# The end of the fused attention pass: how the last group's row sums, scaling and output are issued on the Scalar and Vector engines

A Trainium2 kernel in raw Bass, reviewed for correctness before it was run.

## The reference

~~~python
import numpy as np
import jax
import jax.numpy as jnp
def _softmax(x, axis=-1):
    return jax.nn.softmax(x, axis=axis)
def _gelu(x):
    return jax.nn.gelu(x, approximate=True)
def _silu(x):
    return jax.nn.silu(x)
def _sigmoid(x):
    return jax.nn.sigmoid(x)
def _layernorm(x, axis=-1, eps=1e-5):
    m = jnp.mean(x, axis=axis, keepdims=True)
    v = jnp.var(x, axis=axis, keepdims=True)
    return (x - m) / jnp.sqrt(v + eps)
def _scatter_add(tgt, idx, src, axis=0):
    return tgt.at[idx].add(src)
def _segment_sum(src, seg, n):
    return jax.ops.segment_sum(src, seg, n)
kernel_name = 'mk_adj_preln_d4_adj_256_01d9a2'
def setup_inputs(seed: int = 0):
    np.random.seed(seed)
    _w = jnp.asarray
    def _rec_inputs():
        import jax
        import jax.numpy as jnp
        _gk = jax.random.key(seed)
        x = -0.0005207 + 1.001 * jax.random.normal(jax.random.fold_in(_gk, 1), (4096, 256), jnp.float32)
        _a = jax.random.bernoulli(jax.random.fold_in(_gk, 2), 0.0078125, (4096, 4096))
        adj = _a.astype(jnp.int32)
        return x, adj
    x, adj = _rec_inputs()
    def _L0_gnn_setup():
        import jax, jax.numpy as jnp
        import numpy as np
        N = 8192
        F_IN = 256
        F_OUT = 256
        S = 128
        D_INNER = 512
        def _ln(x, g, b, eps=1e-05):
            m = x.mean(-1, keepdims=True)
            v = ((x - m) ** 2).mean(-1, keepdims=True)
            return (x - m) / jnp.sqrt(v + eps) * g + b
        key = jax.random.key(seed)
        ks = jax.random.split(key, 20)
        s = 0.05
        d = {}
        d['h'] = jax.random.normal(ks[0], (N, F_IN), dtype=jnp.float32)
        d['adj'] = jax.random.randint(ks[1], (N, N), 0, 2, dtype=jnp.int32)
        d['W'] = jax.random.normal(ks[2], (F_IN, F_OUT), dtype=jnp.float32) * s
        d['a_src'] = jax.random.normal(ks[3], (F_OUT, 1), dtype=jnp.float32) * s
        d['a_dst'] = jax.random.normal(ks[4], (F_OUT, 1), dtype=jnp.float32) * s
        d['W_bcdt'] = jax.random.normal(ks[5], (F_OUT, 3 * S), dtype=jnp.float32) * s
        d['b_bcdt'] = jnp.zeros((3 * S,), jnp.float32)
        d['abp_w'] = jax.random.normal(ks[6], (S, F_OUT), dtype=jnp.float32) * s
        d['abp_b'] = jnp.zeros((F_OUT,), jnp.float32)
        d['cp_w'] = jax.random.normal(ks[7], (S, 1), dtype=jnp.float32) * s
        d['cp_b'] = jnp.zeros((1,), jnp.float32)
        d['W_hz'] = jax.random.normal(ks[8], (F_OUT, 2 * D_INNER), dtype=jnp.float32) * s
        d['b_hz'] = jnp.zeros((2 * D_INNER,), jnp.float32)
        d['out_w'] = jax.random.normal(ks[9], (D_INNER, F_OUT), dtype=jnp.float32) * s
        d['out_b'] = jnp.zeros((F_OUT,), jnp.float32)
        d['fe1_w'] = jax.random.normal(ks[10], (F_OUT, D_INNER), dtype=jnp.float32) * s
        d['fe1_b'] = jnp.zeros((D_INNER,), jnp.float32)
        d['fe_ln_g'] = jnp.ones((D_INNER,), jnp.float32)
        d['fe_ln_b'] = jnp.zeros((D_INNER,), jnp.float32)
        d['fe2_w'] = jax.random.normal(ks[11], (D_INNER, F_OUT), dtype=jnp.float32) * s
        d['fe2_b'] = jnp.zeros((F_OUT,), jnp.float32)
        d['A'] = jax.random.uniform(ks[12], (S,), minval=1.0, maxval=64.0, dtype=jnp.float32)
        d['D'] = jnp.ones((1,), jnp.float32)
        d['g1_w'] = jax.random.normal(ks[13], (2 * F_OUT, 2 * F_OUT), dtype=jnp.float32) * s
        d['g1_b'] = jnp.zeros((2 * F_OUT,), jnp.float32)
        d['g_ln_g'] = jnp.ones((2 * F_OUT,), jnp.float32)
        d['g_ln_b'] = jnp.zeros((2 * F_OUT,), jnp.float32)
        d['g2_w'] = jax.random.normal(ks[14], (2 * F_OUT, F_OUT), dtype=jnp.float32) * s
        d['g2_b'] = jnp.zeros((F_OUT,), jnp.float32)
        d['ln_g'] = jnp.ones((F_OUT,), jnp.float32)
        d['ln_b'] = jnp.zeros((F_OUT,), jnp.float32)
        return d
    _L0_gnn_all = _L0_gnn_setup()
    _L0_gnn_in = {k: v for k, v in _L0_gnn_all.items() if k in ('W', 'a_src', 'a_dst', 'W_bcdt', 'b_bcdt', 'abp_w', 'abp_b', 'cp_w', 'cp_b', 'W_hz', 'b_hz', 'out_w', 'out_b', 'fe1_w', 'fe1_b', 'fe_ln_g', 'fe_ln_b', 'fe2_w', 'fe2_b', 'A', 'D', 'g1_w', 'g1_b', 'g_ln_g', 'g_ln_b', 'g2_w', 'g2_b', 'ln_g', 'ln_b', )}
    del _L0_gnn_all
    def _L1_gnn_setup():
        import jax, jax.numpy as jnp
        import numpy as np
        N = 16384
        D = 256
        key = jax.random.key(seed)
        k1, k2, k3, k4 = jax.random.split(key, 4)
        x = jax.random.normal(k1, (N, D), dtype=jnp.float32)
        adj = jax.random.randint(k2, (N, N), 0, 2, dtype=jnp.int32)
        W = jax.random.normal(k3, (D, D), dtype=jnp.float32) * 0.05
        b = jax.random.normal(k4, (D,), dtype=jnp.float32) * 0.05
        return {'x': x, 'adj': adj, 'W': W, 'b': b}
    _L1_gnn_all = _L1_gnn_setup()
    _L1_gnn_in = {k: v for k, v in _L1_gnn_all.items() if k in ('W', 'b', )}
    del _L1_gnn_all
    def _L2_gnn_setup():
        import jax, jax.numpy as jnp
        import numpy as np
        N = 8192
        D = 256
        NEG_SLOPE = 0.01
        MASK_VAL = -1000000000000.0
        key = jax.random.key(seed)
        k1, k2, k3, k4 = jax.random.split(key, 4)
        x = jax.random.normal(k1, (N, D), dtype=jnp.float32)
        adj = jax.random.randint(k2, (N, N), 0, 2, dtype=jnp.int32)
        W = jax.random.normal(k3, (D, D), dtype=jnp.float32) * (1.0 / np.sqrt(D))
        a = jax.random.normal(k4, (2 * D, 1), dtype=jnp.float32) * (1.0 / np.sqrt(2 * D))
        return {'x': x, 'adj': adj, 'W': W, 'a': a}
    _L2_gnn_all = _L2_gnn_setup()
    _L2_gnn_in = {k: v for k, v in _L2_gnn_all.items() if k in ('W', 'a', )}
    del _L2_gnn_all
    def _L3_gnn_setup():
        import jax, jax.numpy as jnp
        import numpy as np
        N = 8192
        D_IN = 256
        D_HID = 256
        D_OUT = 256
        key = jax.random.key(seed)
        k_x, k_a, k_q, k_k, k_v = jax.random.split(key, 5)
        X = jax.random.normal(k_x, (N, D_IN), dtype=jnp.float32)
        A = jax.random.randint(k_a, (N, N), 0, 2, dtype=jnp.int32)
        A = A * (1 - jnp.eye(N, dtype=jnp.int32))
        Wq = jax.random.normal(k_q, (D_IN, D_HID), dtype=jnp.float32) / 10.0
        Wk = jax.random.normal(k_k, (D_IN, D_HID), dtype=jnp.float32) / 10.0
        Wv = jax.random.normal(k_v, (D_IN, D_OUT), dtype=jnp.float32) / 10.0
        return {'X': X, 'A': A, 'Wq': Wq, 'Wk': Wk, 'Wv': Wv}
    _L3_gnn_all = _L3_gnn_setup()
    _L3_gnn_in = {k: v for k, v in _L3_gnn_all.items() if k in ('Wq', 'Wk', 'Wv', )}
    del _L3_gnn_all
    return {
        "x": x,
        "adj": adj,
        "L0_gnn_W": _L0_gnn_in["W"],
        "L0_gnn_a_src": _L0_gnn_in["a_src"],
        "L0_gnn_a_dst": _L0_gnn_in["a_dst"],
        "L0_gnn_W_bcdt": _L0_gnn_in["W_bcdt"],
        "L0_gnn_b_bcdt": _L0_gnn_in["b_bcdt"],
        "L0_gnn_abp_w": _L0_gnn_in["abp_w"],
        "L0_gnn_abp_b": _L0_gnn_in["abp_b"],
        "L0_gnn_cp_w": _L0_gnn_in["cp_w"],
        "L0_gnn_cp_b": _L0_gnn_in["cp_b"],
        "L0_gnn_W_hz": _L0_gnn_in["W_hz"],
        "L0_gnn_b_hz": _L0_gnn_in["b_hz"],
        "L0_gnn_out_w": _L0_gnn_in["out_w"],
        "L0_gnn_out_b": _L0_gnn_in["out_b"],
        "L0_gnn_fe1_w": _L0_gnn_in["fe1_w"],
        "L0_gnn_fe1_b": _L0_gnn_in["fe1_b"],
        "L0_gnn_fe_ln_g": _L0_gnn_in["fe_ln_g"],
        "L0_gnn_fe_ln_b": _L0_gnn_in["fe_ln_b"],
        "L0_gnn_fe2_w": _L0_gnn_in["fe2_w"],
        "L0_gnn_fe2_b": _L0_gnn_in["fe2_b"],
        "L0_gnn_A": _L0_gnn_in["A"],
        "L0_gnn_D": _L0_gnn_in["D"],
        "L0_gnn_g1_w": _L0_gnn_in["g1_w"],
        "L0_gnn_g1_b": _L0_gnn_in["g1_b"],
        "L0_gnn_g_ln_g": _L0_gnn_in["g_ln_g"],
        "L0_gnn_g_ln_b": _L0_gnn_in["g_ln_b"],
        "L0_gnn_g2_w": _L0_gnn_in["g2_w"],
        "L0_gnn_g2_b": _L0_gnn_in["g2_b"],
        "L0_gnn_ln_g": _L0_gnn_in["ln_g"],
        "L0_gnn_ln_b": _L0_gnn_in["ln_b"],
        "L1_gnn_W": _L1_gnn_in["W"],
        "L1_gnn_b": _L1_gnn_in["b"],
        "L2_gnn_W": _L2_gnn_in["W"],
        "L2_gnn_a": _L2_gnn_in["a"],
        "L3_gnn_Wq": _L3_gnn_in["Wq"],
        "L3_gnn_Wk": _L3_gnn_in["Wk"],
        "L3_gnn_Wv": _L3_gnn_in["Wv"],
    }
def reference(x, adj, L0_gnn_W, L0_gnn_a_src, L0_gnn_a_dst, L0_gnn_W_bcdt, L0_gnn_b_bcdt, L0_gnn_abp_w, L0_gnn_abp_b, L0_gnn_cp_w, L0_gnn_cp_b, L0_gnn_W_hz, L0_gnn_b_hz, L0_gnn_out_w, L0_gnn_out_b, L0_gnn_fe1_w, L0_gnn_fe1_b, L0_gnn_fe_ln_g, L0_gnn_fe_ln_b, L0_gnn_fe2_w, L0_gnn_fe2_b, L0_gnn_A, L0_gnn_D, L0_gnn_g1_w, L0_gnn_g1_b, L0_gnn_g_ln_g, L0_gnn_g_ln_b, L0_gnn_g2_w, L0_gnn_g2_b, L0_gnn_ln_g, L0_gnn_ln_b, L1_gnn_W, L1_gnn_b, L2_gnn_W, L2_gnn_a, L3_gnn_Wq, L3_gnn_Wk, L3_gnn_Wv):
    import jax
    import jax.numpy as jnp
    def _L0_gnn_ref(h, adj, W, a_src, a_dst, W_bcdt, b_bcdt, abp_w, abp_b, cp_w, cp_b, W_hz, b_hz, out_w, out_b, fe1_w, fe1_b, fe_ln_g, fe_ln_b, fe2_w, fe2_b, A, D, g1_w, g1_b, g_ln_g, g_ln_b, g2_w, g2_b, ln_g, ln_b):
        import jax, jax.numpy as jnp
        import numpy as np
        N = 8192
        F_IN = 256
        F_OUT = 256
        S = 128
        D_INNER = 512
        def _ln(x, g, b, eps=1e-05):
            m = x.mean(-1, keepdims=True)
            v = ((x - m) ** 2).mean(-1, keepdims=True)
            return (x - m) / jnp.sqrt(v + eps) * g + b
        Wh = h @ W
        e = Wh @ a_src + (Wh @ a_dst).T
        e = jnp.where(e > 0, e, 0.2 * e)
        e = jnp.where(adj > 0, e, jnp.float32(-9000000000000000.0))
        attn = jax.nn.softmax(e, axis=1)
        h_attn = attn @ Wh
        h_enh = jax.nn.silu(_ln(Wh @ fe1_w + fe1_b, fe_ln_g, fe_ln_b)) @ fe2_w + fe2_b
        BCdt = Wh @ W_bcdt + b_bcdt
        B, C, dt = jnp.split(BCdt, 3, axis=1)
        Asm = jax.nn.softmax(dt + A[None, :], axis=1)
        ab = Asm * B @ abp_w + abp_b
        hs = Wh * ab
        hz = hs @ W_hz + b_hz
        h_part, z = jnp.split(hz, 2, axis=1)
        hs = (h_part * jax.nn.silu(z) + h_part * D) @ out_w + out_b
        c_proj = C @ cp_w + cp_b
        hs = hs * (1.0 + c_proj)
        comb = jnp.concatenate([h_attn, hs], axis=1)
        g = jax.nn.sigmoid(jax.nn.silu(_ln(comb @ g1_w + g1_b, g_ln_g, g_ln_b)) @ g2_w + g2_b)
        fused = g * h_attn + (1.0 - g) * hs + h_enh
        return _ln(fused, ln_g, ln_b)
    def _L1_gnn_ref(x, adj, W, b):
        import jax, jax.numpy as jnp
        import numpy as np
        N = 16384
        D = 256
        a = (adj == 1).astype(x.dtype)
        deg = jnp.sum(a, axis=1, keepdims=True)
        agg = jnp.einsum('ij,jf->if', a, x) / deg
        return agg @ W.T + b
    def _L2_gnn_ref(x, adj, W, a):
        import jax, jax.numpy as jnp
        import numpy as np
        N = 8192
        D = 256
        NEG_SLOPE = 0.01
        MASK_VAL = -1000000000000.0
        h = x @ W
        e_src = h @ a[:D, 0]
        e_dst = h @ a[D:, 0]
        e = e_src[:, None] + e_dst[None, :]
        e = jnp.where(e > 0, e, NEG_SLOPE * e)
        att_logits = jnp.where(adj > 0, e, MASK_VAL)
        attention = jax.nn.softmax(att_logits, axis=1)
        h_prime = attention @ h
        return jax.nn.elu(h_prime)
    def _L3_gnn_ref(X, A, Wq, Wk, Wv):
        import jax, jax.numpy as jnp
        import numpy as np
        N = 8192
        D_IN = 256
        D_HID = 256
        D_OUT = 256
        n = A.shape[0]
        Af = A.astype(X.dtype) + jnp.eye(n, dtype=X.dtype)
        Q = X @ Wq
        K = X @ Wk
        V = X @ Wv
        S = Q @ K.T
        mask = jnp.nan_to_num(-jnp.inf * (1.0 - Af), nan=0.0)
        P = jax.nn.softmax(S + mask, axis=1)
        return P @ V
    h = jnp.maximum(_layernorm(x, axis=-1), 0.0)
    x = x + _L0_gnn_ref(h, adj, L0_gnn_W, L0_gnn_a_src, L0_gnn_a_dst, L0_gnn_W_bcdt, L0_gnn_b_bcdt, L0_gnn_abp_w, L0_gnn_abp_b, L0_gnn_cp_w, L0_gnn_cp_b, L0_gnn_W_hz, L0_gnn_b_hz, L0_gnn_out_w, L0_gnn_out_b, L0_gnn_fe1_w, L0_gnn_fe1_b, L0_gnn_fe_ln_g, L0_gnn_fe_ln_b, L0_gnn_fe2_w, L0_gnn_fe2_b, L0_gnn_A, L0_gnn_D, L0_gnn_g1_w, L0_gnn_g1_b, L0_gnn_g_ln_g, L0_gnn_g_ln_b, L0_gnn_g2_w, L0_gnn_g2_b, L0_gnn_ln_g, L0_gnn_ln_b)
    h = jnp.maximum(_layernorm(x, axis=-1), 0.0)
    x = x + _L1_gnn_ref(h, adj, L1_gnn_W, L1_gnn_b)
    h = jnp.maximum(_layernorm(x, axis=-1), 0.0)
    x = x + _L2_gnn_ref(h, adj, L2_gnn_W, L2_gnn_a)
    h = jnp.maximum(_layernorm(x, axis=-1), 0.0)
    x = x + _L3_gnn_ref(h, adj, L3_gnn_Wq, L3_gnn_Wk, L3_gnn_Wv)
    return x
_drawn_inputs = setup_inputs
def setup_inputs(seed=0):
    import zlib
    import numpy as np
    out = dict(_drawn_inputs(seed))
    spreads = {'L0_gnn_b_bcdt': (0.0, 0.38),
     'L0_gnn_abp_b': (0.0, 0.278),
     'L0_gnn_b_hz': (0.0, 0.1),
     'L0_gnn_out_b': (0.0, 0.1),
     'L0_gnn_fe1_b': (0.0, 0.1),
     'L0_gnn_fe_ln_g': (1.0, 0.2),
     'L0_gnn_fe_ln_b': (0.0, 0.1),
     'L0_gnn_fe2_b': (0.0, 0.1),
     'L0_gnn_g1_b': (0.0, 0.287),
     'L0_gnn_g_ln_g': (1.0, 0.6),
     'L0_gnn_g_ln_b': (0.0, 0.8),
     'L0_gnn_g2_b': (0.0, 0.616),
     'L0_gnn_ln_g': (1.0, 0.2),
     'L0_gnn_ln_b': (0.0, 0.1)}
    factors = {'L0_gnn_a_src': 33.172, 'L0_gnn_abp_w': 8.0, 'L0_gnn_A': 8.0}
    for name, (base, spread) in spreads.items():
        noise = np.random.default_rng([zlib.crc32(name.encode()), seed]).standard_normal(out[name].shape)
        drawn = base * np.exp(spread * noise) if base else spread * noise
        out[name] = jnp.asarray(drawn.astype(out[name].dtype))
    for name, factor in factors.items():
        out[name] = (out[name] * factor).astype(out[name].dtype)
    return out
~~~

## The kernel before

This version failed with a data race:

~~~text
RaceCondition: Single-core race (core 0)
WRITE(rden_3) without proper synchronization with prior op WRITE(rden_3) which is DVE instruction #3150, but this WRITE is only synchronized with DVE instructions through #3149.
Prior Instruction I-12013 : DVE Reciprocal wait:S[rows_scaled]>=28 out=[dt.float32@rden_3_set:[[4, 128], [1, 4]]] in=[dt.float32@bank_set+2304:[[4096, 128], [512, 4]]]  update:S[sums_inverted]++1
Current Instruction I-12016 : DVE Reciprocal wait:S[rows_scaled]>=28 out=[dt.float32@rden_3_set:[[4, 128], [1, 4]]] in=[dt.float32@bank_set+2304:[[4096, 128], [512, 4]]]  update:S[sums_inverted]++1
~~~

Parts that the change does not touch are left out, as marked.

~~~python
import math
from contextlib import ExitStack
import concourse.bass as bass
from concourse import mybir
F32 = mybir.dt.float32
F16 = mybir.dt.float16
BF16 = mybir.dt.bfloat16
U8 = mybir.dt.uint8
I32 = mybir.dt.int32
ALU = mybir.AluOpType
ACT = mybir.ActivationFunctionType
AX_X = mybir.AxisListType.X
RMAX = bass.bass_isa.ReduceOp.max
ds = bass.ds
P = 128
N = 4096
D = 256
T = N // P
R = 4
G = T // R
GW = R * P
K = D // P
S = 128
H = 512
HK = H // P
VW = D + 2
EPS = 1e-5
BIG = 32768.0
PSCALE = 16384.0
START = 128
LIFT = 14.0 * math.log(2.0)
FAR = 2.0 ** 100
# ... lines 33 to 75 left out
def build(nc, a, out):
    where, sizes, bias_at, bias_n = layout()
    top = ExitStack()
    mask_d = nc.dram_tensor("mask_d", [G * P, T * GW], U8, kind="Internal").ap()
    x1_d, x2_d, x3_d = (nc.dram_tensor(n, [G * P, R * D], F32, kind="Internal").ap() for n in ("x1", "x2", "x3"))
    hs_d = nc.dram_tensor("hs_d", [G * P, R * D], F32, kind="Internal").ap()
    w_d = nc.dram_tensor("w_d", [G * P, R * D], F32, kind="Internal").ap()
    qT_d = nc.dram_tensor("qT_d", [G * P, 2 * K * GW], F16, kind="Internal").ap()
    named = set()
    def sb(stack, name, shape, dt):
        n = sum(x.split(".")[0] == name for x in named)
        named.add(f"{name}.{n}")
        return stack.enter_context(nc.sbuf_tensor(f"{name}_{n}" if n else name, shape, dt))
    def sem(name):
        return top.enter_context(nc.semaphore(name))
    with top:
        psum = top.enter_context(nc.psum_tensor("bank", [P, 8, 512], F32))
# ... lines 93 to 130 left out
        VA = sb(top, "VA", [P, 2 * T * VW], F16)
        VB = sb(top, "VB", [P, 2 * T * VW], F16)
# ... lines 133 to 140 left out
        BZ, BH, BABP, FEG, FEB, GG, GB = 0, 4, 8, 10, 14, 18, 22
# ... lines 142 to 689 left out
        MS = 4
        Q = T // R
# ... lines 692 to 892 left out
        def finish_layer0(mem, ag):
# ... lines 894 to 918 left out
            V = value(VB)
# ... lines 920 to 1151 left out
        def finish_layer2(mem, ag):
# ... lines 1153 to 1167 left out
            V = value(VA)
# ... lines 1169 to 1202 left out
                        act.wait_ge(pe_s.sem, pe_s.at(g, "kT", k))
                        hi(kT[0][:, k, ds(g * GW, GW)], bank[6 + k][:, :], "kT", k)
                if q == 7:
                    for r in range(R):
                        act.wait_ge(pe_s.sem, pe_s.at(g, "v", r))
                        hi(v_row(V, 0, g * R + r, D), bank[4 + r][:, 0:D], "v", r)
            def dve_part(dve, g, q):
                if q == 1:
                    dve.wait_ge(act_s.sem, act_s.at(g, "ag", R - 1))
                    nc.vector.tensor_scalar(e[:, :], ag[:, :], 0.0, None, ALU.min
                                            ).then_inc(dve_s.sem, dve_s.one("mn"))
                    dve.wait_ge(s_xin, g * 16 + (first_in + 16))
                    dve.wait_ge(s_xout, g * 32 + stores)
                    nc.vector.scalar_tensor_tensor(out=xo[:, :], in0=ag[:, :], scalar=0.0, in1=xg[:, :],
                                                   op0=ALU.max, op1=ALU.add
                                                   ).then_inc(dve_s.sem, dve_s.one("pos"))
                    dve.wait_ge(act_s.sem, act_s.at(g, "e"))
                    dve.wait_ge(dve_s.sem, dve_s.at(g, "pos"))
                    nc.vector.scalar_tensor_tensor(out=xo[:, :], in0=e[:, :], scalar=-1.0, in1=xo[:, :],
                                                   op0=ALU.add, op1=ALU.add).then_inc(dve_s.sem, dve_s.one("x"))
                    moments(dve, g, [(row(xo, r), None) for r in range(R)], stx, mvx, vex, ("xs", "xm", "xv"),
                            (dve_s.sem, dve_s.at(g, "x")))
                    shift(dve, g, nb, mvx, rsx, "nb", "rx")
                if q == 3:
                    for k in range(K):
                        dve.wait_ge(act_s.sem, act_s.at(g, "hT", k))
                        lo(hT[1][:, k, :], bank[4 + k][:, :], hT[0][:, k, :], "hT", k)
                if q == 5:
                    for k in range(K):
                        dve.wait_ge(act_s.sem, act_s.at(g, "qT", k))
                        lo(qT[:, 1, k, :], bank[4 + k][:, :], qT[:, 0, k, :], "qT", k)
                    for k in range(K):
                        dve.wait_ge(act_s.sem, act_s.at(g, "kT", k))
                        c = ds(g * GW, GW)
                        lo(kT[1][:, k, c], bank[6 + k][:, :], kT[0][:, k, c], "kT", k)
                if q == 7:
                    for r in range(R):
                        dve.wait_ge(act_s.sem, act_s.at(g, "v", r))
                        lo(v_row(V, 1, g * R + r, D), bank[4 + r][:, 0:D], v_row(V, 0, g * R + r, D), "v", r)
            def pe_part(pe, g, q):
                if q == 2:
                    pe.wait_ge(dve_s.sem, dve_s.before(g, "v", R - 1))
                    for k in range(K):
                        transposes(pe, bank[4 + k], lambda r: h[:, r * D + k * P:r * D + (k + 1) * P],
                                   lambda r: (act_s.sem, act_s.at(g, "h", r))
                                   ).then_inc(pe_s.sem, pe_s.one("hT", k))
                if q == 4:
                    pe.wait_ge(dve_s.sem, dve_s.at(g, "hT", K - 1))
                    for name, b in (("q", 4), ("k", 6)):
                        for m in range(K):
                            products(pe, bank[b + m][:, :],
                                     [(w("W" + name, k, m * P, (m + 1) * P), (hT[0][:, k, :], hT[1][:, k, :]))
                                      for k in range(K)]).then_inc(pe_s.sem, pe_s.one(name + "T", m))
                if q == 6:
                    pe.wait_ge(dve_s.sem, dve_s.at(g, "kT", K - 1))
                    for r in range(R):
                        products(pe, bank[4 + r][:, 0:D], [(cols(hT, k, r), w("Wv", k)) for k in range(K)]
                                 ).then_inc(pe_s.sem, pe_s.one("v", r))
            return {"sync": sync, "pool": pool_part, "act": act_part, "dve": dve_part, "pe": pe_part, "end": end,
                    "sums_free": sums_free, "V": V}
        def fused_attention():
            pairs = T // 2
            quads = pairs // 2
            ahead = 3
            depth = pairs + ahead
            total = G * pairs
            ring = 6
            fars = 2
            slots = 3
            QW = R * GW
            with ExitStack() as mem, nc.Block() as block:
                fresh = sb(mem, "scores", [P, pairs // 2, 2, GW], F32)
                ph = sb(mem, "ph", [P, ring, 2, GW], F16)
                pl = sb(mem, "pl", [P, ring, 2, GW], F16)
                mask = sb(mem, "mask", [P, slots * QW], U8)
                rden = sb(mem, "rden", [P, R], F32)
                held = VB[:, 0:2 * pairs * GW].bitcast(F32).rearrange("p (a t n) -> p a t n", a=pairs // 2, t=2)
                extra = w_gates[:, 0:4 * ahead * GW].bitcast(F32).rearrange("p (a t n) -> p a t n", a=ahead, t=2)
                qh = s_row[:, 0:2 * K * GW].bitcast(F16).rearrange("p (h a k n) -> p h a k n", h=2, a=2, k=K)
                far = s_row[:, 2 * K * GW:2 * K * GW + fars * GW].bitcast(BF16).rearrange(
                    "p (a t n) -> p a t n", a=fars, t=2)
                xg = s_row[:, 2 * K * GW + fars * GW:2 * K * GW + fars * GW + R * D]
                res = w_later[0][:, 0:2 * R * D].bitcast(F32)
                top = w_later[1][:, 0:4 * GW].bitcast(F32).rearrange("p (t n) -> p t n", t=2)
                m_row = bias3[:, 0:2 * GW].bitcast(F32)
                onto = bias3[:, 2 * GW:4 * GW].bitcast(F32).rearrange("p (r n) -> p r n", r=R)
                scored, added, topped = Count(sem("scores_made")), Count(sem("mask_added")), Count(sem("pair_topped"))
                shifted, exped, high = Count(sem("max_taken")), Count(sem("exp_made")), Count(sem("p_hi_made"))
                low, summed = Count(sem("p_lo_made")), Count(sem("pair_summed"))
                far_made, selfed = Count(sem("far_made")), Count(sem("own_set"))
                joined, turned, coled = Count(sem("top_joined")), Count(sem("top_turned")), Count(sem("top_column"))
                scaled_m, ontoed = Count(sem("top_scaled")), Count(sem("top_onto"))
                spread, rowed = Count(sem("top_spread")), Count(sem("top_row"))
                inverted, ranked, finished = Count(sem("sums_inverted")), Count(sem("rows_scaled")), Count(sem("rows_done"))
                s_mq = [sem(f"mask_ring_loaded_{i}") for i in range(slots)]
                s_qg = [sem(f"q_group_loaded_{i}") for i in range(2)]
                s_xg = sem("x_group_loaded")
                def slot(u):
                    i = u % depth
                    if i < pairs // 2:
                        return held[:, i, :, :]
                    return fresh[:, i - pairs // 2, :, :] if i < pairs else extra[:, i - pairs, :, :]
                def clip(u):
                    return min(max(u, 0), total)
                def taken(n):
                    return clip(n - {pairs - 1: 15, 0: 16, 1: 15}.get(n % pairs, 14))
                def lowered(n):
                    return clip(n - {1: 17, 2: 17}.get(n % pairs, 16))
                def banks(u):
                    b = 2 * (u % 2)
                    return psum[:, b:b + 2, :]
                def mask_pair(u):
                    at = (u // 2 % slots) * QW + (u % 2) * 2 * GW
                    return mask[:, at:at + 2 * GW].rearrange("p (t n) -> p t n", t=2)
                def own_blocks(g):
                    at = ((g * quads + g) % slots) * QW
                    assert at + R * (GW + P) <= slots * QW
                    return mask[:, at:at + R * (GW + P)].rearrange("p (r n) -> p r n", r=R)[:, :, 0:P]
                def four(t):
                    return t.unsqueeze(1).broadcast_to([P, R, P])
                @block.sync
                def _(sp):
                    def load_quad(n):
                        g, q = divmod(n, quads)
                        if n >= slots:
                            sp.wait_ge(far_made.sem, far_made.upto(2 * (n - slots) + 1))
                        at = (n % slots) * QW
                        sp.dma_start(mask[:, at:at + QW], mask_d[g * P:(g + 1) * P, q * QW:(q + 1) * QW]
                                     ).then_inc(s_mq[n % slots], 16)
                    def load_q(g):
                        if g >= 2:
                            sp.wait_ge(scored.sem, scored.upto((g - 1) * pairs - 1))
                        sp.dma_start(qh[:, g % 2, :, :, :].rearrange("p a k n -> p (a k n)"),
                                     qT_d[g * P:(g + 1) * P, :]).then_inc(s_qg[g % 2], 16)
                    def load_x(g):
                        if g >= 1:
                            sp.wait_ge(finished.sem, finished.upto(g - 1))
                        sp.dma_start(xg, x3_d[g * P:(g + 1) * P, :]).then_inc(s_xg, 16)
                    load_q(0)
                    for n in range(slots):
                        load_quad(n)
                    load_q(1)
                    load_x(0)
                    for n in range(slots, G * quads):
                        load_quad(n)
                        g, q = divmod(n, quads)
                        if q == 4 and 1 <= g < G - 1:
                            load_q(g + 1)
                        if q == 6 and 2 <= g:
                            load_x(g - 1)
                    load_x(G - 1)
                    sp.wait_ge(s_out, 16 * G)
                @block.gpsimd
                def _(pool):
                    for g in range(G):
                        pool.wait_ge(finished.sem, finished.upto(g))
                        pool.sem_inc(s_pass[1], 1)
                        nc.gpsimd.dma_start(out[g * P:(g + 1) * P, :], res).then_inc(s_out, 16)
                @block.scalar
                def _(act):
                    def far_pair(u):
                        g, p = divmod(u, pairs)
                        act.wait_ge(s_mq[u // 2 % slots], 16 * (u // 2 // slots + 1))
                        if p // 2 == g:
                            act.wait_ge(selfed.sem, selfed.upto(g))
                        if u >= fars:
                            act.wait_ge(added.sem, added.upto(u - fars))
                        nc.scalar.activation(far[:, u % fars, :, :], mask_pair(u), ACT.Copy, bias=-FAR, scale=FAR
                                             ).then_inc(far_made.sem, 1)
                    def exp_pair(u):
                        act.wait_ge(shifted.sem, shifted.upto(u))
                        nc.scalar.activation(slot(u), slot(u), ACT.Exp).then_inc(exped.sem, 1)
                    def hi_pair(u):
                        act.wait_ge(exped.sem, exped.upto(u))
                        if u >= ring:
                            act.wait_ge(summed.sem, summed.upto(u - ring))
                        nc.scalar.copy(ph[:, u % ring, :, :], slot(u)).then_inc(high.sem, 1)
                    def row_of_tops(g):
                        act.wait_ge(spread.sem, spread.upto(g))
                        if g:
                            act.wait_ge(shifted.sem, shifted.upto(g * pairs - 1))
                        nc.scalar.copy(m_row, bank[0][:, :]).then_inc(rowed.sem, 1)
                    def rows_out(g):
                        act.wait_ge(inverted.sem, inverted.upto(g))
                        if g:
                            act.wait_ge(s_out, 16 * g)
                        for r in range(R):
                            nc.scalar.mul(row(res, r), bank[4 + r][:, 0:D], rden[:, r:r + 1]).then_inc(ranked.sem, 1)
                    far_pair(0)
                    for n in range(total + depth):
                        g, p = divmod(n, pairs)
                        if p == 1 and g:
                            row_of_tops(g - 1)
                        if p == 2 and g >= 2:
                            rows_out(g - 2)
                        if n + 1 < total:
                            far_pair(n + 1)
                        for u in range(taken(n - 1), taken(n)):
                            exp_pair(u)
                            hi_pair(u)
                    rows_out(G - 1)
                @block.vector
                def _(dve):
                    def own_entries(g):
                        own = own_blocks(g)
                        dve.wait_ge(s_mq[(g * quads + g) % slots], 16 * ((g * quads + g) // slots + 1))
                        nc.vector.tensor_tensor(own, own, four(ident8[:, :]), ALU.add).then_inc(selfed.sem, 1)
                    def add_far(u):
                        dve.wait_ge(scored.sem, scored.upto(u))
                        dve.wait_ge(far_made.sem, far_made.upto(u))
                        if u >= depth:
                            dve.wait_ge(low.sem, low.upto(u - depth))
                        nc.vector.tensor_tensor(slot(u), banks(u), far[:, u % fars, :, :], ALU.add
                                                ).then_inc(added.sem, 1)
                    def take_top(u):
                        g, p = divmod(u, pairs)
                        if p == 0:
                            return
                        dve.wait_ge(added.sem, added.upto(u))
                        if p == 1 and g:
                            dve.wait_ge(joined.sem, joined.upto(g - 1))
                            dve.wait_ge(turned.sem, turned.upto(g - 1))
                        if p > 1:
                            dve.wait_ge(topped.sem, topped.upto(g * (pairs - 1) + p - 2))
                        nc.vector.tensor_tensor(top, slot(u - 1) if p == 1 else top, slot(u), ALU.max
                                                ).then_inc(topped.sem, 1)
                    def join_tops(g):
                        dve.wait_ge(topped.sem, topped.upto((g + 1) * (pairs - 1) - 1))
                        nc.vector.tensor_tensor(top[:, 0, :], top[:, 0, :], top[:, 1, :], ALU.max
                                                ).then_inc(joined.sem, 1)
                    def row_of_tops(g):
                        dve.wait_ge(turned.sem, turned.upto(g))
                        nc.vector.tensor_reduce(m_col[:, g * R:(g + 1) * R],
                                                bank[2][:, :].rearrange("p (r n) -> p r n", r=R), AX_X, ALU.max
                                                ).then_inc(coled.sem, 1)
                        dve.wait_ge(coled.sem, coled.upto(g))
                        nc.vector.tensor_scalar(m_col[:, g * R:(g + 1) * R], m_col[:, g * R:(g + 1) * R], LIFT, None,
                                                ALU.subtract).then_inc(scaled_m.sem, 1)
                        dve.wait_ge(scaled_m.sem, scaled_m.upto(g))
                        if g:
                            dve.wait_ge(spread.sem, spread.upto(g - 1))
                        nc.vector.tensor_tensor(onto, four(ident[:, :]),
                                                m_col[:, g * R:(g + 1) * R].unsqueeze(2).broadcast_to([P, R, P]),
                                                ALU.mult).then_inc(ontoed.sem, 1)
                    def take_max(u):
                        dve.wait_ge(rowed.sem, rowed.upto(u // pairs))
                        dve.wait_ge(added.sem, added.upto(u))
                        nc.vector.tensor_tensor(slot(u), slot(u), m_row.unsqueeze(1).broadcast_to([P, 2, GW]),
                                                ALU.subtract).then_inc(shifted.sem, 1)
                    def lo_pair(u):
                        dve.wait_ge(high.sem, high.upto(u))
                        if u >= ring:
                            dve.wait_ge(summed.sem, summed.upto(u - ring))
                        nc.vector.tensor_tensor(pl[:, u % ring, :, :], slot(u), ph[:, u % ring, :, :],
                                                ALU.subtract).then_inc(low.sem, 1)
                    def sums(g):
                        dve.wait_ge(summed.sem, summed.upto((g + 1) * pairs - 1))
                        if g:
                            dve.wait_ge(ranked.sem, ranked.upto(g * R - 1))
                        nc.vector.reciprocal(rden[:, :], psum[:, 4:8, D]).then_inc(inverted.sem, 1)
                    def rows(g):
                        dve.wait_ge(ranked.sem, ranked.upto(g * R + R - 1))
                        dve.wait_ge(s_xg, 16 * (g + 1))
                        nc.vector.tensor_tensor(res, res, xg, ALU.add).then_inc(finished.sem, 1)
                    for n in range(total + depth):
                        g, p = divmod(n, pairs)
                        own = (n + 3) // (pairs + 2)
                        if n == max(0, (pairs + 2) * own - 3) and own < G:
                            own_entries(own)
                        for u in range(lowered(n - 1), lowered(n)):
                            lo_pair(u)
                        if p == 2 and g >= 2:
                            sums(g - 2)
                        if n < total:
                            add_far(n)
                            take_top(n)
                        if p == pairs - 1 and g < G:
                            join_tops(g)
                        if p == 0 and 1 <= g <= G:
                            row_of_tops(g - 1)
                        for u in range(taken(n - 1), taken(n)):
                            take_max(u)
                        if p == 5 and g >= 2:
                            rows(g - 2)
                    sums(G - 1)
                    rows(G - 1)
                @block.tensor
                def _(pe):
                    def score(u):
                        g, p = divmod(u, pairs)
                        if p == 0:
                            pe.wait_ge(s_qg[g % 2], 16 * (g // 2 + 1))
                        if u >= 2:
                            pe.wait_ge(added.sem, added.upto(u - 2))
                        if g and p == 1:
                            pe.wait_ge(coled.sem, coled.upto(g - 1))
                        if g and p == 2:
                            pe.wait_ge(rowed.sem, rowed.upto(g - 1))
                        for i in range(2):
                            c = slice((2 * p + i) * P, (2 * p + i + 1) * P)
                            last = products(pe, bank[2 * (u % 2) + i][:, :],
                                            [((kT[0][:, k, c], kT[1][:, k, c]), (qh[:, g % 2, 0, k, :], qh[:, g % 2, 1, k, :]))
                                             for k in range(K)])
                        last.then_inc(scored.sem, 1)
                    def values(u):
                        g, p = divmod(u, pairs)
                        pe.wait_ge(low.sem, low.upto(u))
                        if g and p == 0:
                            pe.wait_ge(ranked.sem, ranked.upto(g * R - 1))
                        for j in range(2):
                            t = 2 * p + j
                            for i in range(R):
                                acc = bank[4 + i][:, 0:D + 1]
                                c = slice(i * P, (i + 1) * P)
                                nc.tensor.matmul(acc, ph[:, u % ring, j, c], v_row(V, 0, t), start=(t == 0), stop=False)
                                nc.tensor.matmul(acc, ph[:, u % ring, j, c], v_row(V, 1, t), start=False, stop=False)
                                last = nc.tensor.matmul(acc, pl[:, u % ring, j, c], v_row(V, 0, t), start=False,
                                                        stop=(t == T - 1))
                        last.then_inc(summed.sem, 1)
                    def turn(g):
                        pe.wait_ge(joined.sem, joined.upto(g))
                        pe.wait_ge(added.sem, added.upto((g + 1) * pairs - 1))
                        transposes(pe, bank[2], lambda r: top[:, 0, r * P:(r + 1) * P]).then_inc(turned.sem, 1)
                    def spread_row(g):
                        pe.wait_ge(ontoed.sem, ontoed.upto(g))
                        if g + 1 < G:
                            pe.wait_ge(added.sem, added.upto((g + 1) * pairs))
                        nc.tensor.matmul(bank[0][:, :], ones[:, :], onto.rearrange("p r n -> p (r n)"),
                                         start=True, stop=True).then_inc(spread.sem, 1)
                    for n in range(total + depth):
                        g, p = divmod(n, pairs)
                        if p == 2 and n >= depth:
                            values(n - depth)
                        if n < total:
                            score(n)
                        if p == 0 and 1 <= g <= G:
                            turn(g - 1)
                        if p == 1 and 1 <= g <= G:
                            spread_row(g - 1)
                        if p != 2 and n >= depth:
                            values(n - depth)
        aggregate(value(VA), finish_layer0, 0.2, rows_of(VB), sums_first=True)
        aggregate(value(VB), finish_layer1)
        kT = [sb(top, f"kT_{p}", [P, K, N], F16) for p in ("hi", "lo")]
        aggregate(value(VB), finish_layer2, 0.01, rows_of(VA))
        V = value(VA)
        fused_attention()
_NAMES = ["L0_gnn_W", "L0_gnn_a_src", "L0_gnn_a_dst", "L0_gnn_W_bcdt", "L0_gnn_b_bcdt", "L0_gnn_abp_w",
          "L0_gnn_abp_b", "L0_gnn_cp_w", "L0_gnn_cp_b", "L0_gnn_W_hz", "L0_gnn_b_hz", "L0_gnn_out_w",
          "L0_gnn_out_b", "L0_gnn_fe1_w", "L0_gnn_fe1_b", "L0_gnn_fe_ln_g", "L0_gnn_fe_ln_b", "L0_gnn_fe2_w",
          "L0_gnn_fe2_b", "L0_gnn_A", "L0_gnn_D", "L0_gnn_g1_w", "L0_gnn_g1_b", "L0_gnn_g_ln_g",
          "L0_gnn_g_ln_b", "L0_gnn_g2_w", "L0_gnn_g2_b", "L0_gnn_ln_g", "L0_gnn_ln_b", "L1_gnn_b",
          "L2_gnn_W", "L2_gnn_a", "L3_gnn_Wq", "L3_gnn_Wk", "L3_gnn_Wv"]
_FLAT = ("L0_gnn_a_src", "L0_gnn_a_dst", "L0_gnn_cp_w", "L2_gnn_a")
def kernel(**inputs):
    import numpy as np
    import concourse.bacc as bacc
    from concourse.bass_utils import run_bass_kernel_spmd
    x, adj = np.asarray(inputs["x"]), np.asarray(inputs["adj"])
    arrays = {name: np.ascontiguousarray(inputs[name]) for name in _NAMES}
    for name in _FLAT:
        arrays[name] = arrays[name].reshape(-1)
    arrays["L1_gnn_WT"] = np.ascontiguousarray(np.asarray(inputs["L1_gnn_W"]).T)
    arrays["x"] = np.ascontiguousarray(x.reshape(G, R, P, D).transpose(0, 2, 1, 3)).reshape(G * P, R * D)
    arrays["adj"] = np.ascontiguousarray(adj.reshape(G, GW, T, P).transpose(0, 3, 2, 1)).reshape(G * P, T * GW)
    nc = bacc.Bacc("TRN2", target_bir_lowering=False, num_devices=1)
    aps = {name: nc.dram_tensor(f"in_{name}", v.shape, mybir.dt.from_np(v.dtype), kind="ExternalInput").ap()
           for name, v in arrays.items()}
    out = nc.dram_tensor("out_x", (G * P, R * D), F32, kind="ExternalOutput").ap()
    build(nc, aps, out)
    result = run_bass_kernel_spmd(nc, [{f"in_{name}": v for name, v in arrays.items()}], core_ids=[0])
    got = result.results[0]["out_x"]
    return np.ascontiguousarray(got.reshape(G, P, R, D).transpose(0, 2, 1, 3)).reshape(N, D)
~~~

## The change

The main loop of `fused_attention` runs `total + depth` trips, so its last trip already reaches `p == 2` of group index 9 and issues `sums(G - 1)` and `rows_out(G - 1)`. The change drops the second copies after the loops, so each group's reciprocal and its four scaled row blocks are issued exactly once. Only `rows(G - 1)`, whose `p == 5` slot lies past the end of the loop, stays as a trailing call.

~~~diff
--- before.py
+++ after.py
@@ -1399,9 +1399,8 @@
                             far_pair(n + 1)
                         for u in range(taken(n - 1), taken(n)):
                             exp_pair(u)
                             hi_pair(u)
-                    rows_out(G - 1)
                 @block.vector
                 def _(dve):
                     def own_entries(g):
                         own = own_blocks(g)
@@ -1483,9 +1482,8 @@
                         for u in range(taken(n - 1), taken(n)):
                             take_max(u)
                         if p == 5 and g >= 2:
                             rows(g - 2)
-                    sums(G - 1)
                     rows(G - 1)
                 @block.tensor
                 def _(pe):
                     def score(u):
~~~

## The check

The check is the build for the chip, then a run in the instruction-level simulator with its race detector on. The run must end, and the outputs must be finite and agree with the reference within bounds. The ways it can end:

A. it passes
B. a data race: two accesses to the same memory (SBUF, PSUM or DRAM) that nothing orders, a PSUM bank conflict among them
C. a semaphore race: a wait that different increments can meet, or an increment or clear that is not ordered with a wait and can change what the wait sees
D. deadlock or hang: instructions wait on each other for ever, whether the build finds the cycle, the simulator stops, or the run times out
E. NaN or inf turns up in an output or on the way
F. wrong values: finite, but they differ from the reference by more than the check allows
G. a read of memory that was never written or still holds another tile's data, or an access out of bounds
H. the build refuses the kernel: no space, an operand or instruction that the hardware rules do not allow, or a check of the builder such as low-precision accumulation
I. the chip stops the program with an error

## The review, before the run

Constants: `T` = 32, `G` = 8, `pairs` = 16, `quads` = 8, `ahead` = 3, `depth` = 19, `total` = 128. Every compute engine loops n = 0..146. The last three trips are n = 144, 145, 146, which give g = 9 and p = 0, 1, 2.

**The reported race.** On DVE, `if p == 2 and g >= 2: sums(g - 2)` fires at n = 34, 50, ..., 146, so `sums(0)` to `sums(7)` are each issued once. The removed trailing call was the second write of `rden`, with nothing between the two. On ACT, `rows_out(g - 2)` fires on the same trips, giving 0..7 once each and 32 increments of `ranked`. `rows(g - 2)` at `p == 5` fires for n = 37..133, which is groups 0..6, and the trailing `rows(G - 1)` supplies group 7. These counts are right on paper.

**`rden`, `res`, `xg`.**
- `sums(g)` waits for `ranked.upto(g * R - 1)`, so the old `rden` has been read.
- `rows_out` waits for `inverted` and for `s_out` at 16·g, so `res` is free.
- `load_x(g)` waits for `finished.upto(g - 1)`. Eight loads give 128 on `s_xg`, the value that `rows(7)` needs.

**Slots and banks.**
- There are 8 held, 8 fresh and 3 extra slots, 19 in all. `add_far(u)` waits for `low.upto(u - depth)`.
- Score banks 0–3 alternate by pair. Bank 2 is guarded by `coled` and bank 0 by `rowed` and `added`.
- Banks 4–7 restart only after `ranked.upto(g * R - 1)`.
- `lowered` reaches 128 at n = 144 and `taken` reaches 128 well before the end, so no pair is left unprocessed.

**Numerics.** A mask of 0, 1 or 2 becomes −2^100, 0 or +2^100. This matches the reference, where an own entry of 2 becomes a huge positive number. The lifted exponent peaks at 2^14 and fits fp16. Nothing here looks wrong.

**The row of maxima in the tail trips.** This is the place that deserves the least trust. The three engines that cooperate on it do not use the same bound:
- PE: `if p == 1 and 1 <= g <= G: spread_row(g - 1)`, so g = 1..8 and `spread` gets 8 increments.
- DVE: `if p == 0 and 1 <= g <= G: row_of_tops(g - 1)`, so g = 1..8.
- ACT: `if p == 1 and g: row_of_tops(g - 1)`, with no upper bound on g.

At n = 145, g = 9 and p = 1, so ACT issues `row_of_tops(8)`. Its first line is `act.wait_ge(spread.sem, spread.upto(g))`. The old message shows that `upto(27)` waits for 28, so this wait is for 9. `spread` ends at 8, and no instruction remains that could raise it.

ACT therefore stops at n = 145, one trip before `rows_out(7)` at n = 146. `ranked` stays at 28. DVE's `rows(7)` waits for `ranked` to reach 32. The gpsimd queue waits for `finished` to reach 8, and sync waits for `s_out` to reach 128. All four stand for ever.

The earlier failure fits this. DVE's `sums(7)` needs only `summed` at 128 and `ranked` at 28. Neither depends on ACT passing n = 145, because every `exp_pair` and `hi_pair` was issued earlier. DVE could therefore reach the duplicate reciprocal and raise the race while ACT was already stuck. With the duplicate gone, nothing reports before the stall.

With a depth of 17 the loop would have ended at n = 144 and this trip would not exist. The three extra slots push it to 146.

**Could something else fail first?** The earlier run reached the last reciprocal without another race or refusal, and the change adds no instruction. A new race or build error before the stall is unlikely.

Chances: A 3%, B 1%, C 1%, D 93%, E 0.5%, F 0.5%, G 0.5%, H 0.5%, I 0%.

Forecast: D

## The result

The version deadlocked.

~~~text
DeadlockException: Deadlock detected!
simulate(): machine quiescent with 5 timeline(s) still parked — deadlock:
  core 0 I-10246: parked on SemWait { wait: SyncWait { sync_type: semaphore, id: 151, ant_name: Some("top_spread"), wait_mode: sem_ge_imm, wait_value: Some(9), wait_reg: None }, receive_overhead_ns: 4 }
  core 0 I-12009: parked on SemWait { wait: SyncWait { sync_type: semaphore, id: 154, ant_name: Some("rows_scaled"), wait_mode: sem_ge_imm, wait_value: Some(32), wait_reg: None }, receive_overhead_ns: 11 }
  core 0 I-16975: parked on SemWait { wait: SyncWait { sync_type: semaphore, id: 131, ant_name: Some("out_stored"), wait_mode: sem_ge_imm, wait_value: Some(128), wait_reg: None }, receive_overhead_ns: 0 }
  core 0 I-16983: parked on SemWait { wait: SyncWait { sync_type: semaphore, id: 97, ant_name: Some("barrier_Pool_Activation_PE_DVE_SP_release"), wait_mode: sem_ge_imm, wait_value: Some(1), wait_reg: None }, receive_overhead_ns: 12 }
  core 0 I-9145: parked on SemWait { wait: SyncWait { sync_type: semaphore, id: 155, ant_name: Some("rows_done"), wait_mode: sem_ge_imm, wait_value: Some(8), wait_reg: None }, receive_overhead_ns: 8 }
  The program has branches, so an instruction said to be still to come may never run.
  Core 0: ACT is stuck at I-10246 (EventSemaphore, just before kernel.py:1384): top_spread (Sem151) is 8 and must be >= 9. Everything found on this core that adds to it has run; PE I-16523 (Matmult, kernel.py:1528) is the last in program order.
  Core 0: PL is stuck at I-9145 (EventSemaphore, just before kernel.py:1360): rows_done (Sem155) is 7 and must be >= 8. DVE I-12010 (TensorTensor, kernel.py:1465) would add 1, but comes 1 instruction after I-12009, where DVE is stuck.
  Core 0: DVE is stuck at I-12009 (EventSemaphore, just before kernel.py:1465): rows_scaled (Sem154) is 28 and must be >= 32. ACT I-10250 (Activation, kernel.py:1390) would add 1, but comes 3 instructions after I-10246, where ACT is stuck; 3 more instructions would add to it.
  Core 0: SP is stuck at I-16975 (UnconditionalBranch, just after kernel.py:1340): out_stored (Sem131) is 112 and must be >= 128. PL I-9146 (DMACopy, kernel.py:1360) would add 16, but comes 1 instruction after I-9145, where PL is stuck.
  Core 0: PE is stuck at I-16983 (EventSemaphore, just after kernel.py:1517): barrier_Pool_Activation_PE_DVE_SP_release (Sem97) is 0 and must be >= 1. PL I-16990 (EventSemaphore) would add 4, but comes 5 instructions after I-9145, where PL is stuck.
~~~

## The repair

A later version passed the same check. Against the failing version:

~~~diff
--- before.py
+++ after.py
@@ -1385,19 +1385,19 @@
                     def rows_out(g):
                         act.wait_ge(inverted.sem, inverted.upto(g))
                         if g:
                             act.wait_ge(s_out, 16 * g)
                         for r in range(R):
                             nc.scalar.mul(row(res, r), bank[4 + r][:, 0:D], rden[:, r:r + 1]).then_inc(ranked.sem, 1)
                     far_pair(0)
                     for n in range(total + depth):
                         g, p = divmod(n, pairs)
-                        if p == 1 and g:
+                        if p == 1 and 1 <= g <= G:
                             row_of_tops(g - 1)
                         if p == 2 and g >= 2:
                             rows_out(g - 2)
                         if n + 1 < total:
                             far_pair(n + 1)
                         for u in range(taken(n - 1), taken(n)):
                             exp_pair(u)
                             hi_pair(u)
                 @block.vector
@@ -1412,19 +1412,19 @@
                         if u >= depth:
                             dve.wait_ge(low.sem, low.upto(u - depth))
                         nc.vector.tensor_tensor(slot(u), banks(u), far[:, u % fars, :, :], ALU.add
                                                 ).then_inc(added.sem, 1)
                     def take_top(u):
                         g, p = divmod(u, pairs)
                         if p == 0:
                             return
                         dve.wait_ge(added.sem, added.upto(u))
-                        if p == 1 and g:
+                        if p == 1 and 1 <= g <= G:
                             dve.wait_ge(joined.sem, joined.upto(g - 1))
                             dve.wait_ge(turned.sem, turned.upto(g - 1))
                         if p > 1:
                             dve.wait_ge(topped.sem, topped.upto(g * (pairs - 1) + p - 2))
                         nc.vector.tensor_tensor(top, slot(u - 1) if p == 1 else top, slot(u), ALU.max
                                                 ).then_inc(topped.sem, 1)
                     def join_tops(g):
                         dve.wait_ge(topped.sem, topped.upto((g + 1) * (pairs - 1) - 1))
                         nc.vector.tensor_tensor(top[:, 0, :], top[:, 0, :], top[:, 1, :], ALU.max
~~~

## Which parts matter

Each of these was run through the same check:

- only the part of the repair at lines 1394 to 1394 (from `if p == 1 and g:`) of the failing version: passed the check
- only the part of the repair at lines 1421 to 1421 (from `if p == 1 and g:`) of the failing version: deadlocked, as before

## Why

The cause is ACT's test `if p == 1 and g:` in the main loop of `fused_attention`. It has no upper bound on `g`. The other two engines that share the work on the row of maxima do have one:
- PE uses `if p == 1 and 1 <= g <= G: spread_row(g - 1)`.
- DVE uses `if p == 0 and 1 <= g <= G: row_of_tops(g - 1)`.

The loop runs `total + depth` = 128 + 19 = 147 trips. Trips n = 144, 145 and 146 have g = 9 and p = 0, 1 and 2, while `G` is 8.

The work at the end of each stream, in code order, is as follows.
- PE issues its last `spread_row`, number 7, at n = 129. The semaphore `top_spread` therefore ends at 8. At n = 146 PE issues `values(127)` and has no compute left.
- ACT reaches n = 145 with g = 9 and p = 1. It issues `row_of_tops(8)`, whose first line is `act.wait_ge(spread.sem, spread.upto(g))`, a wait for 9. Only after that, at n = 146, does it come to `rows_out(7)`.
- DVE issues `sums(7)` at n = 146 and then, after the loop, `rows(7)`. That call waits for `ranked.upto(31)`, which is 32.
- The gpsimd queue in its last trip waits for `finished` at 8. Sync ends on `sp.wait_ge(s_out, 16 * G)`, which is 128.

ACT waits for a ninth increment that no instruction makes. The tool says so: "top_spread (Sem151) is 8 and must be >= 9. Everything found on this core that adds to it has run". The four multiplies of `rows_out(7)` sit behind that wait, so `rows_scaled` stays at 28, seven groups of four. DVE therefore stops short of 32, `rows_done` stays at 7, and `out_stored` stays at 7 · 16 = 112. PE has finished its own work and is parked on the barrier release. Of the five waits, ACT's is the only one with no increment still to come; the rest follow from it.

The unbounded test was already in the version before. There the trailing `sums(G - 1)` repeated the reciprocal into `rden`, and the race detector stopped the run. DVE could reach that repeat without ACT passing n = 145, because it needs only `summed` at 128 and `ranked` at 28. The two removed lines were true duplicates. Removing them took away the race and let the run go on to the stall.

The repair at line 1394, `if p == 1 and 1 <= g <= G:`, passed on its own. It is a cure. There is no ninth group, and `taken(142)` is already 128, so every `take_max` has been issued and no code needs the extra copy into `m_row`. With the call skipped, ACT goes straight on to `rows_out(7)`, and the chain through DVE, gpsimd and sync is released.

The repair at line 1421, inside `take_top`, has nothing to do with the fault. Run alone it deadlocked as before. `take_top` is called only under `if n < total`, where g is at most 7, so the new upper bound always holds there, and for g = 0 both forms of the test are false.

Two things are not settled. No run shows the version before with line 1394 corrected and the duplicates kept, so that the race would still come is not run. The definition of `upto` is left out, but the printed wait values agree with an argument of k meaning k + 1.

## On a chip

It would hang a chip too: ACT would wait for a semaphore value that no instruction in the program can produce, and the last group's rows would never be stored. The code and the tool's count show this, and the Trainium skill, "Debugging Trainium Hangs", names unsatisfiable semaphore waits as a cause of kernel hangs; a run on a chip is not run.

## The review in hindsight

The review named the right line and the right letter. The step that decided it was counting the last three trips, n = 144 to 146, and then comparing the bound that each engine puts on the same piece of work. "ACT: `if p == 1 and g: row_of_tops(g - 1)`, with no upper bound on g" is exactly what the passing repair changes. The review also carried the count through to the values the tool prints: 8 against 9 for `spread`, 28 against 32 for `ranked`, a wait for 8 on `finished` and one for 128 on `s_out`.

It also explained why the earlier run reported a race first: DVE's duplicate reciprocal did not depend on ACT passing n = 145. That kept it from taking the earlier message as proof that the rest of the tail was sound.

One small gap: "All four stand for ever" leaves out PE. PE finishes its own work but is parked at the barrier, so the tool lists five.

## What to carry to other kernels

Where a software-pipelined loop runs extra trips to drain, evaluate every engine's condition for those trips with real numbers, and compare the bounds on the engine that increments a semaphore and the engine that waits for it. A lower-bound test such as `and g` can be right on every steady trip and still issue a wait for an increment that never comes in the drain. When a change removes the thing that raised an error, trace what follows that point as well, because the earlier stop may have hidden a second fault.
